# A change to a kernel

A Trainium2 kernel in Tile for eight cores. Each change is traced through the code before it is run; then its result is given, and at the end why.

## The inputs

From the reference program:

~~~python
kernel_name = 'mk_adj_resnorm_d1_adj_r2_ec4b5b'
_drawn_inputs = setup_float32
def setup_float32(seed: int=0):
    np.random.seed(seed)
    _w = jnp.asarray
    def _rec_inputs():
        import jax
        import jax.numpy as jnp
        _gk = jax.random.key(0)
        x = -0.0005207 + 1.001 * jax.random.normal(jax.random.fold_in(_gk, 1), (4096, 128), jnp.float32)
        _a = jax.random.bernoulli(jax.random.fold_in(_gk, 2), 0.00195312, (4096, 4096))
        _a = jnp.logical_or(_a, jnp.swapaxes(_a, -1, -2))
        _a = jnp.logical_or(_a, jnp.eye(4096, dtype=bool))
        _af = _a.astype(jnp.float32)
        _af = _af * jax.random.uniform(jax.random.fold_in(_gk, 3), (4096, 4096), jnp.float32, 0.05, 1)
        adj = _af
        return (x, adj)
    x, adj = _rec_inputs()
    def _L0_gnn_setup():
        import jax, jax.numpy as jnp
        import numpy as np
        N = 4096
        D = 128
        L = 3
        def _cxin_conv(x, a, eps, W, b):
            ax = a @ x
            h = ax + (1.0 + eps[0]) * ax
            for i in range(L):
                h = jax.nn.relu(h @ W[i].T + b[i])
            return h
        key = jax.random.key(0)
        ks = jax.random.split(key, 8)
        s = 1.0 / np.sqrt(D)
        return {'x1': jax.random.normal(ks[0], (N, D), jnp.float32), 'x2': jax.random.normal(ks[1], (N, D), jnp.float32), 'G1': jax.random.uniform(ks[2], (N, N), jnp.float32), 'G2': jax.random.uniform(ks[3], (N, N), jnp.float32), 'eps1': jnp.zeros((1,), jnp.float32), 'eps2': jnp.zeros((1,), jnp.float32), 'W1': jax.random.normal(ks[4], (L, D, D), jnp.float32) * s, 'b1': jnp.zeros((L, D), jnp.float32), 'W2': jax.random.normal(ks[5], (L, D, D), jnp.float32) * s, 'b2': jnp.zeros((L, D), jnp.float32), 'Wm': jax.random.normal(ks[6], (D, 2 * D), jnp.float32) * (1.0 / np.sqrt(2 * D)), 'bm': jnp.zeros((D,), jnp.float32)}
    _L0_gnn_all = _L0_gnn_setup()
    _L0_gnn_in = {k: v for k, v in _L0_gnn_all.items() if k in ('x2', 'eps1', 'eps2', 'W1', 'b1', 'W2', 'b2', 'Wm', 'bm')}
    del _L0_gnn_all
    return {'x': x, 'adj': adj, 'L0_gnn_x2': _L0_gnn_in['x2'], 'L0_gnn_eps1': _L0_gnn_in['eps1'], 'L0_gnn_eps2': _L0_gnn_in['eps2'], 'L0_gnn_W1': _L0_gnn_in['W1'], 'L0_gnn_b1': _L0_gnn_in['b1'], 'L0_gnn_W2': _L0_gnn_in['W2'], 'L0_gnn_b2': _L0_gnn_in['b2'], 'L0_gnn_Wm': _L0_gnn_in['Wm'], 'L0_gnn_bm': _L0_gnn_in['bm']}
def setup_float32(seed=0):
    import zlib
    import numpy as np
    out = dict(_drawn_inputs(seed))
    spreads = {'L0_gnn_b1': (0.0, 0.1), 'L0_gnn_b2': (0.0, 0.1), 'L0_gnn_bm': (0.0, 0.1)}
    factors = {}
    for name, (base, spread) in spreads.items():
        noise = np.random.default_rng([zlib.crc32(name.encode()), seed]).standard_normal(out[name].shape)
        drawn = base * np.exp(spread * noise) if base else spread * noise
        out[name] = jnp.asarray(drawn.astype(out[name].dtype))
    for name, factor in factors.items():
        out[name] = (out[name] * factor).astype(out[name].dtype)
    return out
def setup_inputs():
    return {k: jnp.asarray(v).astype(jnp.bfloat16) for k, v in setup_float32(0).items()}
~~~

## The kernel

This version passes the check below.

~~~python
import concourse.bass as bass
import concourse.tile as tile
from concourse import mybir
from concourse.libnrt import (
    PhysicalAddress,
    get_dma_mask_from_physical,
    logical_to_physical_core_id,
)
from concourse.masks import make_identity
BF = mybir.dt.bfloat16
F32 = mybir.dt.float32
ACT = mybir.ActivationFunctionType
ALU = mybir.AluOpType
EPS = 1e-5
ROWS = 512
KW = 2048
CHUNKS = [(0, 1024), (1024, 1024)]
BLOCKS = [("P", 0, 256), ("P", 256, 256), ("O", 0, 256), ("O", 256, 128), ("O", 384, 128)]
OWN = BLOCKS[2:]
MAIN = [
    ("P", 0, 0, 128), ("P", 0, 128, 128), ("P", 0, 256, 256),
    ("O", 0, 0, 256), ("O", 0, 256, 256),
    ("P", 1, 0, 256), ("P", 1, 256, 256),
    ("O", 1, 0, 256), ("O", 1, 256, 128), ("O", 1, 384, 128),
]
LOADS = [
    ("A", "P", 0, 0, 128), ("A", "P", 0, 128, 128), ("A", "P", 0, 256, 256),
    ("A", "O", 0, 0, 256), ("A", "O", 0, 256, 256),
    ("X", 1, 0), ("A", "P", 1, 0, 512), "W",
    ("A", "O", 1, 0, 256), ("A", "O", 1, 256, 256), "R",
]
SPLIT = [False, True, True]
EVERY = [3, 3, 3]
LOOK = 8
PREP_AT = 31
WARM = 9
ET = mybir.EngineType
def input_shard_spec():
    return {"adj": (("core_a", "core_b"), "hbm"), "L0_gnn_x2": ("hbm", None)}
def kernel(tc, ins, outs):
    nc = tc.nc
    x, adj = ins["x"], ins["adj"]
    x2 = ins["L0_gnn_x2"]
    eps1, eps2 = ins["L0_gnn_eps1"], ins["L0_gnn_eps2"]
    W1, b1 = ins["L0_gnn_W1"], ins["L0_gnn_b1"]
    W2, b2 = ins["L0_gnn_W2"], ins["L0_gnn_b2"]
    Wm, bm = ins["L0_gnn_Wm"], ins["L0_gnn_bm"]
    out = outs[0]
    def target(arm, rank):
        dst = PhysicalAddress.from_phys(
            logical_to_physical_core_id(arm.logical - arm.logical % 8 + rank, arm.node_id_4)
        )
        return dst, get_dma_mask_from_physical(arm.pa.phys, dst.phys)
    with (
        tc.sbuf_pool(name="const", bufs=1) as const,
        tc.sbuf_pool(name="big", bufs=1) as big,
        tc.psum_pool(name="acc", bufs=1) as accp,
        tc.psum_pool(name="ps", bufs=3) as psp,
    ):
        zero = const.tile([128, 512], BF, name="zero")
        nc.vector.memset(zero[:], 0.0)
        epsc = const.tile([128, 1], F32, name="epsc")
        nc.vector.memset(epsc[:], EPS)
        ones = const.tile([1, 128], BF, name="ones")
        nc.vector.memset(ones[:], 1.0)
        ident = const.tile([128, 128], BF, name="ident")
        make_identity(nc, ident[:])
        X = [
            [big.tile([128, cw // 128, 128], BF, name=f"X{ci}_{br}") for br in range(2)]
            for ci, (_, cw) in enumerate(CHUNKS)
        ]
        A = {}
        wn = const.tile([128, 8, 128], BF, name="wn")
        def load_x(ci, br, eng, off):
            c0, cw = CHUNKS[ci]
            src = (x, x2)[br][bass.ds(off + c0, cw), :] if br == 0 else x2[c0 : c0 + cw, :]
            eng.dma_start(out=X[ci][br][:], in_=src.rearrange("(p k) d -> p k d", p=128))
        def load_a(who, ci, r0, nr, off):
            c0, cw = CHUNKS[ci]
            seg = cw // 4
            t = big.tile([128, nr // 32, seg], BF, name=f"A{who}{ci}_{r0}")
            A.setdefault((who, ci), []).append((r0, nr, t))
            for a in range(4):
                nc.sync.dma_start(
                    out=t[32 * a : 32 * a + 32],
                    in_=adj[bass.ds(off + r0, nr), c0 + a * seg : c0 + (a + 1) * seg].rearrange(
                        "(i p) f -> p i f", p=32
                    ),
                )
        def load_w():
            nc.sync.dma_start(
                out=wn[:, 0:3], in_=W1.rearrange("l o i -> (l o) i").rearrange("(p k) i -> p k i", k=3)
            )
            nc.sync.dma_start(
                out=wn[:, 3:6], in_=W2.rearrange("l o i -> (l o) i").rearrange("(p k) i -> p k i", k=3)
            )
            nc.sync.dma_start(out=wn[:, 6:8], in_=Wm.rearrange("o (h i) -> o h i", h=2))
        with tc.manual_schedule(engines={ET.PE, ET.DVE, ET.Activation, ET.SP}):
            load_x(0, 1, nc.scalar, 0)
            load_x(1, 1, nc.scalar, 0)
            ppid = nc.gpsimd.partition_id()
            load_x(0, 0, nc.gpsimd, (ppid % 2) * KW)
            pid = nc.sync.partition_id()
            half = pid % 2
            where = {"O": half * ROWS, "P": ROWS - half * ROWS}
            xr = [const.tile([128, nr // 128, 128], BF, name=f"xr{i}") for i, (_, _, nr) in enumerate(OWN)]
            for item in LOADS:
                if item == "W":
                    load_w()
                elif item == "R":
                    for i, (_, r0, nr) in enumerate(OWN):
                        nc.sync.dma_start(
                            out=xr[i][:],
                            in_=x[bass.ds(pid * ROWS + r0, nr), :].rearrange("(p k) d -> p k d", p=128),
                        )
                elif item[0] == "X":
                    load_x(*item[1:], nc.sync, half * KW)
                else:
                    load_a(*item[1:], where[item[1]])
            wps = psp.tile([128, 512], F32, name="wps", tag="m")
            for _ in range(WARM):
                nc.tensor.matmul(wps[:], zero[:, 0:128], zero[:], start=True, stop=True)
            warm = const.tile([128, 1], F32, name="warm")
            nc.scalar.activation(warm[:], epsc[:], ACT.Sqrt)
            bn = const.tile([8, 128], BF, name="bn")
            nc.gpsimd.dma_start(out=bn[0:3], in_=b1[:, :])
            nc.gpsimd.dma_start(out=bn[3:6], in_=b2[:, :])
            bm4 = const.tile([1, 4, 128], BF, name="bm4")
            nc.gpsimd.dma_start(out=bm4[:], in_=bm[:].unsqueeze(0).unsqueeze(0).to_broadcast([1, 4, 128]))
            ep = const.tile([128, 2], BF, name="ep")
            nc.gpsimd.dma_start(out=ep[:, 0:1], in_=eps1[:].unsqueeze(0).to_broadcast([128, 1]))
            nc.gpsimd.dma_start(out=ep[:, 1:2], in_=eps2[:].unsqueeze(0).to_broadcast([128, 1]))
            recv = [const.tile([128, 7, nr // 128, 128], BF, name=f"recv{i}") for i, (_, _, nr) in enumerate(OWN)]
            for r in recv:
                nc.gpsimd.memset(r[:], 0.0)
            part = [const.tile([128, 2, 256], BF, name=f"part{i}") for i in range(2)]
            mine = [const.tile([128, 2, 256], BF, name=f"mine{i}") for i in range(2)]
            wT = const.tile([128, 8, 128], BF, name="wT")
            bT = const.tile([128, 6], F32, name="bT")
            e2 = const.tile([128, 2], F32, name="e2")
            def prep():
                for h in range(2):
                    pw = psp.tile([128, 3, 128], BF, name="pw", tag="m")
                    for k in range(3):
                        nc.tensor.transpose(pw[:, k], wn[:, 3 * h + k], ident[:])
                    nc.scalar.copy(
                        wT[:, 3 * h : 3 * h + 3].rearrange("i l o -> i (l o)").rearrange("i (p k) -> i k p", k=3),
                        pw[:],
                    )
                pm = psp.tile([128, 3, 128], BF, name="pm", tag="m")
                for k in range(2):
                    nc.tensor.transpose(pm[:, k], wn[:, 6 + k], ident[:])
                nc.tensor.transpose(pm[:, 2, 0:6], bn[0:6], ident[0:6, 0:6])
                nc.scalar.copy(wT[:, 6:8], pm[:, 0:2])
                nc.scalar.copy(bT[:], pm[:, 2, 0:6])
                nc.scalar.activation(e2[:], ep[:], ACT.Copy, bias=2.0)
            tags = ["fin0", "fin1", "acc0", "acc1", "acc2"]
            acc = [
                accp.tile([128, 512], F32, name=f"acc{i}", tag=tags[i])[:, 0 : 2 * nr].rearrange(
                    "p (b i q) -> p b i q", b=2, q=32
                )
                for i, (_, _, nr) in enumerate(BLOCKS)
            ]
            started = [False] * len(BLOCKS)
            T = {}
            def transp(who, ci, r0, nr, b):
                nb, ni = CHUNKS[ci][1] // 256, nr // 32
                (src,) = [
                    t[:, (r0 - a0) // 32 : (r0 - a0) // 32 + ni] for a0, n, t in A[who, ci] if a0 <= r0 and r0 + nr <= a0 + n
                ]
                A32 = src.rearrange("p i f -> p (i f)").bitcast(F32)
                A32 = A32.rearrange("p (i j b) -> p i b j", i=ni, b=nb)
                t = big.tile([128, ni, 32, 2], BF, name=f"T{who}{ci}_{r0}_{b}")
                t32 = t[:].rearrange("p i q t -> p (i q t)").bitcast(F32).rearrange("p (i q) -> p i q", i=ni)
                nc.vector.transpose(t32, A32[:, :, b, :])
                T[who, ci, r0, b] = t
            def mm(who, ci, r0, nr, b, brs):
                t = T[who, ci, r0, b]
                for tt in range(2):
                    for br in brs:
                        for i, (w, s0, snr) in enumerate(BLOCKS):
                            lo, hi = max(r0, s0), min(r0 + nr, s0 + snr)
                            if w != who or lo >= hi:
                                continue
                            i0, n = (lo - r0) // 32, (hi - lo) // 32
                            o0 = (lo - s0) // 32
                            nc.tensor.matmul(
                                acc[i][:, br, o0 : o0 + n],
                                X[ci][br][:, b * 2 + tt, :],
                                t[:, i0 : i0 + n, :, tt],
                                start=not started[i],
                                stop=who == "P" and ci == 1 and b == 3 and tt == 1 and br == 1 and hi == s0 + snr,
                            )
                            started[i] = True
            def add(i):
                _, s0, snr = OWN[i]
                for br in range(2):
                    nc.tensor.matmul(
                        acc[2 + i][:, br],
                        ident[:],
                        mine[s0 // 256][:, br, s0 % 256 : s0 % 256 + snr],
                        start=False,
                        stop=br == 1,
                    )
            Y = {}
            def mlp(i, split):
                _, r0, nr = OWN[i]
                nk = nr // 128
                fin = accp.tile([128, 512], F32, name=f"fin{i}", tag="acc0" if i == 2 else f"fin{i}")
                fin = fin[:, 0:nr].rearrange("p (k d) -> p k d", d=128)
                nc.tensor.matmul(fin, ident[:], xr[i][:], start=True, stop=False)
                nc.tensor.matmul(fin, ones[:], bm4[:, 0:nk], start=False, stop=False)
                h = []
                for br in range(2):
                    t = const.tile([128, nr], BF, name=f"h{i}_{br}_0")
                    src = acc[2 + i][:, br].rearrange("p i q -> p (i q)")
                    if br == 0 or not split:
                        nc.scalar.activation(t[:], src, ACT.Copy, scale=e2[:, br : br + 1])
                    else:
                        nc.vector.tensor_scalar(t[:], src, e2[:, br : br + 1], None, ALU.mult)
                    h.append(t)
                yield
                for l in range(3):
                    for br in range(2):
                        p = psp.tile([128, nr], F32, name=f"mm{i}_{br}", tag="m")
                        nc.tensor.matmul(p[:], wT[:, 3 * br + l], h[br][:], start=True, stop=True)
                        t = const.tile([128, nr], BF, name=f"h{i}_{br}_{l + 1}")
                        bias = bT[:, 3 * br + l : 3 * br + l + 1]
                        if br == 0 or not split:
                            nc.scalar.activation(t[:], p[:], ACT.Relu, bias=bias)
                        else:
                            nc.vector.tensor_scalar(t[:], p[:], bias, 0.0, ALU.add, ALU.max)
                        h[br] = t
                    yield
                for br in range(2):
                    hv = h[br][:].rearrange("p (r k) -> p k r", k=nk)
                    for k in range(nk):
                        nc.tensor.matmul(
                            fin[:, k], hv[:, k], wT[:, 6 + br], start=False, stop=(br == 1 and k == nk - 1)
                        )
                st = const.tile([128, nk, 6], F32, name=f"st{i}")
                mv = const.tile([128, nk, 2], F32, name=f"mv{i}")
                for k in range(nk):
                    nc.vector.bn_stats(st[:, k], fin[:, k])
                for k in range(nk):
                    nc.vector.bn_aggr(mv[:, k], st[:, k])
                sd = const.tile([128, nk], F32, name=f"sd{i}")
                nc.scalar.activation(sd[:], mv[:, :, 1], ACT.Sqrt, bias=epsc[:])
                yield
                rs = const.tile([128, nk], F32, name=f"rs{i}")
                nc.vector.reciprocal(rs[:], sd[:])
                y = const.tile([128, nk, 128], BF, name=f"y{i}")
                for k in range(nk):
                    nc.vector.tensor_scalar(
                        y[:, k], fin[:, k], mv[:, k, 0:1], rs[:, k : k + 1], ALU.subtract, ALU.mult
                    )
                Y[i] = y
                yield
            steps = []
            for n, (who, ci, r0, nr) in enumerate(MAIN):
                bs = range(CHUNKS[ci][1] // 256)
                if n:
                    steps += [(who, ci, r0, nr, b, (0, 1)) for b in bs]
                else:
                    steps += [(who, ci, r0, nr, b, (br,)) for br in (1, 0) for b in bs]
            done = set()
            def ahead(s):
                for q in steps[s : s + LOOK + 1]:
                    if q[:5] not in done:
                        done.add(q[:5])
                        transp(*q[:5])
            def exchange():
                with tc.collective(
                    replica_groups=[list(range(8))], shared_outs=[m[:] for m in mine], sems=2,
                    alternate_barrier_sems=True,
                ) as cc:
                    for arm in tc.SwitchCoreId([mybir.EngineType.Pool], n=512):
                        dst, mask = target(arm, (arm.logical % 8) ^ 1)
                        for i in range(2):
                            cc.remote_dma(
                                mine[i][:],
                                part[i][:],
                                remote_sem=cc.sems[i],
                                pid=dst.pnc,
                                routing_id=dst.rid,
                                dma_engine_mask=mask,
                            )
                        for i in range(2):
                            cc.wait_inc(cc.sems[i], 16, acquire=[mine[i][:]])
            live = []
            for s, st_ in enumerate(steps):
                ahead(s)
                mm(*st_)
                if s == PREP_AT:
                    prep()
                for g in list(live):
                    g[1] += 1
                    if g[1] % g[2] == 0 and next(g[0], "end") == "end":
                        live.remove(g)
                who, ci, r0, nr, b, brs = st_
                for i, (w, s0, snr) in enumerate(BLOCKS):
                    if (w, s0 + snr) != (who, r0 + nr) or ci != 1 or b != 3:
                        continue
                    if w == "P":
                        nc.scalar.copy(part[i][:], acc[i].rearrange("p b i q -> p b (i q)"))
                        if i == 1:
                            exchange()
                    else:
                        add(i - 2)
                        g = [mlp(i - 2, SPLIT[i - 2]), 0, EVERY[i - 2]]
                        next(g[0])
                        live.append(g)
            while live:
                for g in list(live):
                    if next(g[0], "end") == "end":
                        live.remove(g)
        with tc.collective(
            replica_groups=[list(range(8))], shared_outs=[r[:] for r in recv], sems=len(OWN),
            alternate_barrier_sems=True,
        ) as cc:
            cc.wait_entry_barrier(synchronizes=[r[:] for r in recv])
            for arm in tc.SwitchCoreId([mybir.EngineType.Pool], n=512):
                rank = arm.logical % 8
                dst, mask = target(arm, 0)
                for i in range(len(OWN)):
                    if rank:
                        cc.remote_dma(
                            recv[i][:, rank - 1],
                            Y[i][:],
                            remote_sem=cc.sems[i],
                            pid=dst.pnc,
                            routing_id=dst.rid,
                            dma_engine_mask=mask,
                        )
                    else:
                        cc.wait_inc(cc.sems[i], 3 * 16 + 4 * 8, acquire=[recv[i][:]])
        ov = out.rearrange("(r n) d -> r n d", r=8)
        def store(eng, i, own):
            _, r0, nr = OWN[i]
            if own:
                eng.dma_start(out=out[r0 : r0 + nr].rearrange("(p k) d -> p (k d)", p=128), in_=Y[i][:].rearrange("p k d -> p (k d)"))
            else:
                eng.dma_start(
                    out=ov[1:8, r0 : r0 + nr].rearrange("r (p k) d -> p r (k d)", p=128),
                    in_=recv[i][:].rearrange("p r k d -> p r (k d)"),
                )
        with tc.manual_schedule(engines={ET.Activation, ET.SP}):
            store(nc.sync, 0, True)
            store(nc.sync, 1, True)
            store(nc.sync, 0, False)
            store(nc.scalar, 2, True)
            store(nc.sync, 1, False)
            store(nc.scalar, 2, False)
~~~

## The check

Each version is built for the chip and then run in the instruction-level simulator with its race detector on. The run must end, and the outputs must be finite and agree with the reference within bounds. A version can fail by a data race, a semaphore race, a deadlock, NaN or inf, wrong values, a read of memory that it has not written, or a refusal by the build. The simulator fills memory that was never written with NaN and refuses most reads of bytes that still belong to an earlier tile. Tile gives a tile its slot at its first write; tiles of one tag take their slots in the order in which the code first writes them, while other ready work may be reordered; a deadlock over slots is found when the kernel is built.

## Change 1, to the kernel above

~~~diff
--- before.py
+++ after.py
@@ -18,22 +18,25 @@
 BLOCKS = [("P", 0, 256), ("P", 256, 256), ("O", 0, 256), ("O", 256, 128), ("O", 384, 128)]
 OWN = BLOCKS[2:]
 MAIN = [
-    ("P", 0, 0, 128), ("P", 0, 128, 128), ("P", 0, 256, 256),
-    ("O", 0, 0, 256), ("O", 0, 256, 256),
+    ("P", 0, 0, 256), ("P", 0, 256, 256),
+    ("O", 0, 0, 256),
     ("P", 1, 0, 256), ("P", 1, 256, 256),
-    ("O", 1, 0, 256), ("O", 1, 256, 128), ("O", 1, 384, 128),
+    ("O", 1, 0, 256),
+    ("O", 0, 256, 128), ("O", 1, 256, 128),
+    ("O", 0, 384, 128), ("O", 1, 384, 128),
 ]
 LOADS = [
-    ("A", "P", 0, 0, 128), ("A", "P", 0, 128, 128), ("A", "P", 0, 256, 256),
-    ("A", "O", 0, 0, 256), ("A", "O", 0, 256, 256),
-    ("X", 1, 0), ("A", "P", 1, 0, 512), "W",
-    ("A", "O", 1, 0, 256), ("A", "O", 1, 256, 256), "R",
+    ("A", 2, "P", 0, 0, 256), ("X", 0, 0), ("A", 2, "P", 0, 256, 256),
+    ("A", 2, "O", 0, 0, 256),
+    ("X", 1, 0), ("A", 2, "P", 1, 0, 256), ("A", 2, "P", 1, 256, 256),
+    ("A", 1, "O", 1, 0, 256), "W",
+    ("A", 1, "O", 0, 256, 256), ("A", 1, "O", 1, 256, 256), "R",
 ]
-SPLIT = [False, True, True]
+ENGS = ["AA", "VV", "AV"]
 EVERY = [3, 3, 3]
 LOOK = 8
-PREP_AT = 31
-WARM = 9
+PREP_AT = 26
+WARM = 11
 ET = mybir.EngineType
 def input_shard_spec():
     return {"adj": (("core_a", "core_b"), "hbm"), "L0_gnn_x2": ("hbm", None)}
@@ -75,15 +78,16 @@
             c0, cw = CHUNKS[ci]
             src = (x, x2)[br][bass.ds(off + c0, cw), :] if br == 0 else x2[c0 : c0 + cw, :]
             eng.dma_start(out=X[ci][br][:], in_=src.rearrange("(p k) d -> p k d", p=128))
-        def load_a(who, ci, r0, nr, off):
+        def load_a(who, ci, r0, nr, queues):
             c0, cw = CHUNKS[ci]
             seg = cw // 4
             t = big.tile([128, nr // 32, seg], BF, name=f"A{who}{ci}_{r0}")
             A.setdefault((who, ci), []).append((r0, nr, t))
             for a in range(4):
-                nc.sync.dma_start(
+                eng, off = queues[a % len(queues)]
+                eng.dma_start(
                     out=t[32 * a : 32 * a + 32],
-                    in_=adj[bass.ds(off + r0, nr), c0 + a * seg : c0 + (a + 1) * seg].rearrange(
+                    in_=adj[bass.ds(off[who] + r0, nr), c0 + a * seg : c0 + (a + 1) * seg].rearrange(
                         "(i p) f -> p i f", p=32
                     ),
                 )
@@ -98,11 +102,13 @@
         with tc.manual_schedule(engines={ET.PE, ET.DVE, ET.Activation, ET.SP}):
             load_x(0, 1, nc.scalar, 0)
             load_x(1, 1, nc.scalar, 0)
-            ppid = nc.gpsimd.partition_id()
-            load_x(0, 0, nc.gpsimd, (ppid % 2) * KW)
             pid = nc.sync.partition_id()
             half = pid % 2
-            where = {"O": half * ROWS, "P": ROWS - half * ROWS}
+            ahalf = nc.scalar.partition_id() % 2
+            where = [
+                (nc.sync, {"O": half * ROWS, "P": ROWS - half * ROWS}),
+                (nc.scalar, {"O": ahalf * ROWS, "P": ROWS - ahalf * ROWS}),
+            ]
             xr = [const.tile([128, nr // 128, 128], BF, name=f"xr{i}") for i, (_, _, nr) in enumerate(OWN)]
             for item in LOADS:
                 if item == "W":
@@ -116,7 +122,7 @@
                 elif item[0] == "X":
                     load_x(*item[1:], nc.sync, half * KW)
                 else:
-                    load_a(*item[1:], where[item[1]])
+                    load_a(*item[2:], where[: item[1]])
             wps = psp.tile([128, 512], F32, name="wps", tag="m")
             for _ in range(WARM):
                 nc.tensor.matmul(wps[:], zero[:, 0:128], zero[:], start=True, stop=True)
@@ -203,7 +209,7 @@
                         stop=br == 1,
                     )
             Y = {}
-            def mlp(i, split):
+            def mlp(i, engs):
                 _, r0, nr = OWN[i]
                 nk = nr // 128
                 fin = accp.tile([128, 512], F32, name=f"fin{i}", tag="acc0" if i == 2 else f"fin{i}")
@@ -214,7 +220,7 @@
                 for br in range(2):
                     t = const.tile([128, nr], BF, name=f"h{i}_{br}_0")
                     src = acc[2 + i][:, br].rearrange("p i q -> p (i q)")
-                    if br == 0 or not split:
+                    if engs[br] == "A":
                         nc.scalar.activation(t[:], src, ACT.Copy, scale=e2[:, br : br + 1])
                     else:
                         nc.vector.tensor_scalar(t[:], src, e2[:, br : br + 1], None, ALU.mult)
@@ -226,7 +232,7 @@
                         nc.tensor.matmul(p[:], wT[:, 3 * br + l], h[br][:], start=True, stop=True)
                         t = const.tile([128, nr], BF, name=f"h{i}_{br}_{l + 1}")
                         bias = bT[:, 3 * br + l : 3 * br + l + 1]
-                        if br == 0 or not split:
+                        if engs[br] == "A":
                             nc.scalar.activation(t[:], p[:], ACT.Relu, bias=bias)
                         else:
                             nc.vector.tensor_scalar(t[:], p[:], bias, 0.0, ALU.add, ALU.max)
@@ -307,7 +313,7 @@
                             exchange()
                     else:
                         add(i - 2)
-                        g = [mlp(i - 2, SPLIT[i - 2]), 0, EVERY[i - 2]]
+                        g = [mlp(i - 2, ENGS[i - 2]), 0, EVERY[i - 2]]
                         next(g[0])
                         live.append(g)
             while live:
~~~

### Trace

1. Hunks in order.
   - Constants: `MAIN` becomes ten groups in a new order. `LOADS` gains a queue count per A item and an `("X", 0, 0)`. `SPLIT` becomes `ENGS`, `PREP_AT` goes 31→26 and `WARM` goes 9→11. Touched: A tiles, T tiles, the five acc banks, tag "m".
   - `load_a`: takes `queues`; the four 32-partition DMAs rotate over (engine, offset) pairs.
   - Preamble: the gpsimd load of `X[0][0]` is removed, a scalar-engine `partition_id` is added, and `where` becomes a list.
   - Call site: `load_a(*item[2:], where[: item[1]])`.
   - `mlp(i, engs)`: two engine choices use `engs[br] == "A"`.
   - Call site: `ENGS[i - 2]`.

2. Argument unpacking. `("A", 2, "P", 0, 0, 256)` gives `item[2:]` = ("P", 0, 0, 256) and `where[:2]`, so `load_a` gets who, ci, r0, nr, queues. `("X", 0, 0)` gives `load_x(0, 0, nc.sync, half * KW)`. "W" and "R" are tested by equality first. All shapes line up.

3. Is each dynamic offset computed on the engine that uses it? For an item with two queues, at a=0,2 the pair is (`nc.sync`, offsets from `half`); at a=1,3 it is (`nc.scalar`, offsets from `ahalf`). `half` derives from `nc.sync.partition_id()` and `ahalf` from `nc.scalar.partition_id()`. Each register stays with its own engine. `ppid` has no other use. With half=1: O = 512, P = 0 on both queues, so all four quarters of a tile come from the same rows. Rows reach at most 512+256+256 = 1024, as before.

4. Two queues into one tile. Partitions 0-31 and 64-95 come by SP, 32-63 and 96-127 by ACT: disjoint bytes. The Trainium skill says completion is not FIFO across DMAs, so the reader must be ordered after all four. The reader is `nc.vector.transpose(t32, A32[:, :, b, :])` over 128 partitions of a Tile tile, and dependencies come from the tile's access history; all four DMAs are writers traced before it. Plain copies on SP and ACT are legal HWDGE transfers: bf16 to bf16, no cast.

5. Who writes `X[0][0]` now? The sync queue's second load item, the same region as before (rows half*2048 onward, 1024 of them). Its first reader is step 4 (`brs=(0,)`), traced later.

6. Does every `MAIN` group find exactly one A tile?
   - A["P",0], A["O",0], A["P",1] and A["O",1] each hold (0,256) and (256,256).
   - ("P",0,0,256): only a0=0 matches.
   - ("O",0,256,128): a0=0 fails as 384 > 256; a0=256 matches, slice 0:4.
   - ("O",0,384,128): a0=256, 512 ≤ 512, slice 4:8. ("O",1,384,128) is the same.
   
   The single-element unpack holds ten times. Each slice covers whole i rows, so `p i f -> p (i f)` stays contiguous.

7. T tiles. Names such as `TO0_256_b` and `TO0_384_b` are distinct. Each (who, ci) still totals 16 i-rows × 64 × 2 B × 4 b = 8 KiB per partition, and A still totals 8 KiB per pair. Splitting or merging groups leaves the sums as they were.

8. Step numbering. Group 0 makes 8 steps (0-7), the other nine make 4 each: P0/256 8-11, O0/0 12-15, P1/0 16-19, P1/256 20-23, O1/0 24-27, O0/256 28-31, O1/256 32-35, O0/384 36-39, O1/384 40-43.

9. Could a block be finished before all its matmuls? Block 0 triggers at 19, having 0-7 and 16-19. Block 1 triggers at 23, having 8-11 and 20-23, then `exchange()`. Block 2 triggers at 27 with 12-15 and 24-27. Block 3 (end 384) triggers at 35 with 28-31 and 32-35. Block 4 triggers at 43 with 36-39 and 40-43. The condition `ci != 1 or b != 3` blocks the ci=0 groups. Each block gets eight 128-row contractions per chunk and branch.

10. Start flags. Block 0: step 0, tt=0, br=1 starts and clears the bank; br=0 first lands at step 4 with bits clear and overwrites. Block 3 now starts at step 28, tt=0, br=0; br=1 then overwrites on clear bits, and later writes add. Each acc tile has its own bank: 2·256·4 B = 2 KiB, of which blocks 3 and 4 use 1 KiB. One `start` per bank, matching the Trainium skill's rule for groups sharing a bank. `add` at 27/35/43 follows its block's start, so `start=False` accumulates onto set bits.

11. PSUM slots. Five accp tags plus three "m" buffers make eight banks. `fin0` at step 27 needs acc[0], last read by the part copy at 19. `fin1` at 35 needs acc[1], last read at 23. `fin2` (tag acc0) at 43 needs acc[2], last read by mlp(0)'s first pair of activations, emitted at 27. acc1 and acc2 are first written late, at 28 and 36, but each is the sole tile of its tag. No slot waits on a later instruction.

12. Does `prep` precede its users? At s=26 `prep()` writes wT, bT and e2; mlp(0) opens at 27. `wn` arrives by "W" on SP, which has no compute to wait for. Tag "m" order: wps, pw, pw, pm, then mm tiles; each is released by a copy or activation emitted earlier than the fourth-later writer. The 11 warm matmuls each use `start=True` into unread wps.

13. Manual order on PE, DVE, ACT and SP: can a cycle form? ACT gets 2 x2 loads and 10 A quarters, all into fresh tiles with no data to wait for. DVE transposes run up to 8 steps ahead and depend only on loads. PE at 27 waits for `mine`, delivered by the Pool exchange, which needs the part copies of steps 19 and 23. Every wait points backward in trace order, on each core of a pair alike.

14. mlp cadence. mlp(0) advances at 30, 33, 36 (layers), 39 (stats), 42 (y). mlp(1) advances at 38, 41, then drains. mlp(2) starts at 43 and drains. All Y entries exist before the final collective.

15. Engine legality. mlp(1) "VV" puts br=0 on VectorE: `tensor_scalar` with a PSUM input, fp32 [P,1] scalar and bf16 SBUF output, the form already used for br=1. One tensor input, so the two-SBUF-input hang rule does not apply. mlp(0) "AA" uses `activation` with scale or bias pointers; Relu and Copy from PSUM are fine. Same-bank reads by ACT and DVE (mlp(2) on acc[4]) are serialized by Tile.

16. Numerics. The same products are summed in fp32 in another order; `part` is still rounded to bf16 once. No mask, scale or index changed.

17. Weighing. No fault follows from steps 2-16. The riskiest new access is the A tile filled by two DMA queues with per-engine offsets; it closes on `eng, off = queues[a % len(queues)]` with `off[who]` from the same engine, plus the tracked tile read by the transpose. What remains is builder behaviour not visible here, such as the scalar-engine partition id. The forecast is that the version will pass.

Verdict before the run: it passes the check (chance of passing: 88 in 100).

### Result

The version passed the check.

## Why change 1 passed

A near version read memory that it had not written, or went out of bounds:

~~~text
concourse.bass_interp.WorkerFailure: Worker process crashed during simulation: 3 (exit code 1), 4 (exit code 1), 7 (exit code 1)
Worker 3 raised RuntimeError: Attempt to read data for sbuf tensor e2_215 (id: 39) accessed memory that's uninitialized
(The other workers' errors are in this exception's `raised`, and on stderr.)
~~~

From that version to this one:

~~~diff
--- before.py
+++ after.py
@@ -36,5 +36,5 @@
 EVERY = [3, 3, 3]
 LOOK = 8
-PREP_AT = 31
+PREP_AT = 26
 WARM = 11
 ET = mybir.EngineType
~~~

The place most easily broken is the start of `mlp(0)`. The reordered `MAIN` takes ("O", 1, 0, 256) in steps 24 to 27, so block 2 completes at step 27. `next(g[0])` then emits `nc.scalar.activation(t[:], src, ACT.Copy, scale=e2[:, br : br + 1])`. The only writer of `e2` is the last line of `prep()`, called under `if s == PREP_AT:`. With `PREP_AT = 26` that call is traced one step earlier, so Tile records the writer and the read follows it.

The near version has 31 there. `mlp(0)` is traced at step 27 and its first layer at step 30, both before `prep()`. Tile links a read only to writers already traced, so the activation had no producer to wait for. The message names `e2_215` as uninitialized; the opening activation of `mlp(0)` is the likely reader. `wT` and `bT` would have been read early too (not run as far as that).

In the kernel before the change, ("O", 1, 0, 256) held steps 32 to 35, so 31 was early enough. Moving the group eight steps forward used up that margin. The deciding rule comes from the code's trace order together with Tile's tracking by access history; the message confirms it.

On a chip. No chip run of this version is shown, and a pass in the simulator leaves that open.

The trace in hindsight. The forecast was right, and step 12 decided it: "at s=26 `prep()` writes wT, bT and e2; mlp(0) opens at 27", resting on the numbering of step 8, which recounts correctly.

Step 12 is false on the "m" slots. "each is released by a copy or activation emitted earlier than the fourth-later writer": with `bufs=3` the third-later tile can already need the slot; `wps` has no reader at all; and the mm tiles of a "V" branch are released by `nc.vector.tensor_scalar`. The conclusion survives.

Step 16 is false on "summed in fp32 in another order". Each PSUM element still adds `ci` 0 and then `ci` 1, with `b` and `tt` rising, as before the change; what moved is the order between blocks, and branch 0 of `mlp(1)` from ScalarE to VectorE.

The pass settles, for the simulator, the doubt left in step 17 about `nc.scalar.partition_id()`, and the two-queue filling of one A tile.

To carry over. When a change reorders an unrolled step list, renumber the steps and check that every call pinned to a fixed index, as `PREP_AT` is, is still traced before the first reader of the tiles it writes.
